# A change to a kernel

A Trainium2 kernel in raw Bass. Each change is traced through the code before it is run; then its result is given, and at the end why.

## The inputs

From the reference program:

~~~python
kernel_name = 'mk_conv_seq_d2_conv_nhwc512_r4_3c9ce2'
~~~

The reference program's inputs, by name, type and shape:

~~~text
x: float32 [4, 32, 32, 128]
L0_conv_attn_mask: float32 [16, 64, 64]
L0_conv_norm1_g: float32 [128]
L0_conv_norm1_b: float32 [128]
L0_conv_qkv_w: float32 [384, 128]
L0_conv_qkv_b: float32 [384]
L0_conv_proj_w: float32 [128, 128]
L0_conv_proj_b: float32 [128]
L0_conv_norm2_g: float32 [128]
L0_conv_norm2_b: float32 [128]
L0_conv_fc1_w: float32 [1024, 128]
L0_conv_fc1_b: float32 [1024]
L0_conv_fc2_w: float32 [128, 512]
L0_conv_fc2_b: float32 [128]
L1_conv_Wq: float32 [128, 16]
L1_conv_bq: float32 [16]
L1_conv_Wk: float32 [128, 16]
L1_conv_bk: float32 [16]
L1_conv_Wv: float32 [128, 128]
L1_conv_bv: float32 [128]
L1_conv_gamma: float32 [1]
~~~

## The kernel

This version passes the check below. Parts that the changes do not touch are left out, as marked.

~~~python
from contextlib import ExitStack
import concourse.bass as bass
import numpy as np
from concourse import mybir
F32 = mybir.dt.float32
F16 = mybir.dt.float16
BF16 = mybir.dt.bfloat16
ALU = mybir.AluOpType
ACT = mybir.ActivationFunctionType
AX = mybir.AxisListType
B, H, W, DIM = 4, 32, 32, 128
WIN, SHIFT = 8, 4
HEADS, HD = 16, 8
NWIN = (H // WIN) * (W // WIN)
WTOK = WIN * WIN
PAIRS = NWIN * B // 2
TOK = B * H * W
CHUNK = 512
CHUNKS = TOK // CHUNK
TPC = CHUNK // 128
HIDDEN = 4 * DIM
HBLK = HIDDEN // 128
CQK = DIM // 8
# ... lines 24 to 26 left out
WSCALE = 64.0
MSCALE = 256.0
VSCALE = 16.0
# ... lines 30 to 32 left out
BUFS = 4
def at(start, size):
    return bass.ds(start, size)
def build(nc, t):
    ctx = ExitStack()
    with ctx:
        def sb(name, shape, dt=F32):
            return ctx.enter_context(nc.sbuf_tensor(name, shape, dt))
        def sem(name):
            return ctx.enter_context(nc.semaphore(name))
# ... lines 43 to 52 left out
        ident = sb("ident", [128, 128])
        ident16 = sb("ident16", [128, 128], F16)
        identb = sb("identb", [128, 128], BF16)
        proj_w = sb("proj_w", [128, DIM])
        proj_ws = sb("proj_ws", [128, DIM])
        proj_w16 = sb("proj_w16", [128, 2, DIM], F16)
        proj_b = sb("proj_b", [128, DIM])
        fc1_w = sb("fc1_w", [128, 2 * HIDDEN])
        fc1_w16 = sb("fc1_w16", [128, 2, 2 * HIDDEN], F16)
        fc1_b = sb("fc1_b", [128, 2 * HBLK])
        fc1_bias = sb("fc1_bias", [128, 2 * HBLK])
        fc2_w = sb("fc2_w", [128, HBLK, DIM])
# ... lines 65 to 70 left out
        ln_const = sb("ln_const", [128, 3, TPC])
        mask_max = sb("mask_max", [128, 1])
        mask_any = sb("mask_any", [128, 1])
        x_all = sb("x_all", [128, PAIRS, DIM])
# ... lines 75 to 90 left out
        mask_f = until_mlp.enter_context(nc.sbuf_tensor("mask_f", [128, 2, NWIN, WTOK], F32))
        mask16 = until_mlp.enter_context(nc.sbuf_tensor("mask16", [128, 3, 2, NWIN, WTOK], BF16))
        xn_all = until_mlp.enter_context(nc.sbuf_tensor("xn_all", [128, PAIRS, 2, 128], F16))
        v_hi = until_mlp.enter_context(nc.sbuf_tensor("v_hi", [128, 2, HP, 2, 2, HD + 1], F16))
        v_lo = until_mlp.enter_context(nc.sbuf_tensor("v_lo", [128, 2, HP, 2, 2, HD + 1], F16))
        q_rows = until_mlp.enter_context(nc.sbuf_tensor("q_rows", [128, BUFS, HEADS, ROWS], F16))
        k_rows = until_mlp.enter_context(nc.sbuf_tensor("k_rows", [128, 2, HEADS, ROWS], F16))
# ... lines 98 to 103 stand in the diff
        rest_loaded = sem("rest_loaded")
        x_loaded = [sem(f"x_loaded{c}") for c in range(CHUNKS)]
# ... lines 106 to 113 left out
        qkv_b_ready = sem("qkv_b_ready")
        proj_w_scaled = sem("proj_w_scaled")
# ... lines 116 to 122 stand in the diff
        mask_summed = sem("mask_summed")
        mask_known = sem("mask_known")
# ... lines 125 to 130 left out
        ln_stats = sem("ln_stats")
        ln_pool = sem("ln_pool")
# ... lines 133 to 139 stand in the diff
        v_done = sem("v_done")
        rope_done = sem("rope_done")
# ... lines 142 to 161 left out
        norm_done = sem("norm_done")
        def wait(eng, s, value):
# ... lines 164 to 170 stand in the diff
        a_lo = sem("a_lo")
        a_turned = sem("a_turned")
# ... lines 173 to 195 left out
        def mlp_pool(pool):
            def rstd_of(c, u):
                pool.wait_ge(l2_stats, c * 2 + 2)
                wait(pool, l2_norm, c - 1)
                pool.tensor_tensor(veps2[:, u, :], mv2[:, u, :, 1], ln_const[:, 1, :], ALU.add).then_inc(l2_pool, 1)
                pool.tensor_tensor(nmean2[:, u, :], mv2[:, u, :, 0], ln_const[:, 2, :], ALU.mult).then_inc(l2_pool, 1)
                pool.wait_ge(l2_pool, c * 3 + 2)
                pool.tensor_tensor(rstd2[:, u, :], veps2[:, u, :], ln_const[:, 0, :], ALU.pow).then_inc(l2_pool, 1)
                pool.wait_ge(l2_pool, c * 3 + 3)
                pool.tensor_tensor(nmr2[:, u, :], nmean2[:, u, :], rstd2[:, u, :], ALU.mult).then_inc(l2_rstd, 1)
            def low_of_a(c, u):
# ... lines 207 to 209 left out
                pool.tensor_tensor(al[:, u].rearrange("p t d -> p (t d)"),
                                   a_all[:, at(c * TPC, TPC)].rearrange("p t e h d -> p (t e h d)"),
                                   ah[:, u].rearrange("p t d -> p (t d)"), ALU.subtract).then_inc(a_lo, 1)
            def residual(c, u):
                pool.wait_ge(rest_loaded, REST_LOADS)
                wait(pool, x1_ready, c - 1)
                pool.tensor_tensor(xb[:, u], x_all[:, at(c * TPC, TPC)],
                                   proj_b[:].unsqueeze(1).broadcast_to([128, TPC, DIM]), ALU.add).then_inc(xb_ready, 1)
            def body(c, u):
                if in_range(c, 0):
                    rstd_of(c, u)
                if in_range(c, -1):
                    low_of_a(c + 1, 1 - u)
                if in_range(c, -1):
                    residual(c + 1, 1 - u)
            def early(left):
# ... lines 226 to 229 left out
                if left == 1:
                    rstd_of(0, 0)
                    pool.wait_ge(fc1_w_hi, 1)
                    pool.tensor_tensor(fc1_w16[:, 1, :], w_scaled[:], fc1_w16[:, 0, :], ALU.subtract).then_inc(fc1_w_lo, 1)
# ... lines 234 to 246 left out
        def mlp_pe(pe):
# ... lines 248 to 291 left out
            def body(c, u):
                v = 1 - u
                if in_range(c, 0):
                    project(c, u)
                if in_range(c, 1):
                    for k in range(HBLK):
                        fc1(c - 1, v, k)
                        if 1 <= k < HBLK - 1:
                            fc2(c - 1, k - 1)
                if in_range(c, -1):
                    turn_a_waits(c + 1)
                if in_range(c, 1):
                    fc2(c - 1, HBLK - 2)
                if in_range(c, -1):
                    turn_a(v)
                if in_range(c, 0):
                    turn_y(c, u)
                if in_range(c, 1):
                    fc2(c - 1, HBLK - 1)
                    for k in range(TPC):
                        last = pe.matmul(ps[:, OUT_BANK, 128 * k:128 * k + 128], x1[:, v, k, :], ident[:],
                                         start=False, stop=True, skip_group_check=True)
                    last.then_inc(mlp_done, 1)
# ... lines 315 to 330 left out
        def mlp_dve(dve):
# ... lines 332 to 373 left out
            def body(c, u):
                if in_range(c, 0):
                    residual_sum(c, u)
                if in_range(c, 1):
                    hidden(c - 1, 0)
                if in_range(c, 0):
                    statistics(c, u)
                if in_range(c, 1):
                    hidden(c - 1, 1)
                if in_range(c, 0):
                    normalise(c, u)
                if in_range(c, 1):
                    hidden(c - 1, 2)
                    hidden(c - 1, 3)
                if in_range(c, -1):
                    turned_a(c + 1, 1 - u)
                if in_range(c, 0):
                    turned_y(c, u)
# ... lines 392 to 410 left out
        def mlp_act(act):
            def gate(b, k):
                act.wait_ge(gate_done, b * HBLK + k + 1)
                wait(act, h_done, b * HBLK + k - 1)
                act.activation(sg[:, k % 2, :], ps[:, GATE_BANK[k % 2], :], ACT.Silu,
                               bias=fc1_bias[:, HBLK + k:HBLK + k + 1], scale=1.0 / WSCALE).then_inc(silu_done, 1)
            def high_of_a(c, u):
                act.wait_ge(norm_done, min(c * TPC + TPC, PAIRS) if isinstance(c, int) else PAIRS)
# ... lines 419 to 423 left out
            def high_of_y(c, u):
                act.wait_ge(l2_turned, c + 1)
                act.activation(y_t[:, u, 0, :], ps[:, YT_BANK, :], ACT.Copy).then_inc(l2_hi, 1)
            def body(c, u):
                if in_range(c, 2):
                    act.wait_ge(mlp_done, c - 1)
                    act.activation(x2_all[:, :, at(c * 2 - 4, 2), :],
                                   ps[:, OUT_BANK, :].rearrange("p (w b q) -> p b w q", w=2, b=B),
                                   ACT.Identity, bias=cols[:, 0:1], scale=1.0).then_inc(x2_done, 1)
                if in_range(c, 1):
                    gate(c - 1, 0)
                    gate(c - 1, 1)
                if in_range(c, -1):
                    high_of_a(c + 1, 1 - u)
                if in_range(c, 1):
                    gate(c - 1, 2)
                    gate(c - 1, 3)
                if in_range(c, 0):
                    high_of_y(c, u)
            def early(left):
# ... lines 444 to 449 left out
                if left == 2:
                    act.wait_ge(fc1_w_scaled, 1)
                    act.activation(fc1_w16[:, 0, :], w_scaled[:], ACT.Copy).then_inc(fc1_w_hi, 1)
                if left == 1:
                    high_of_a(1, 1)
                    act.activation(fc2_ws[:].rearrange("p k d -> p (k d)"), fc2_w[:].rearrange("p k d -> p (k d)"),
                                   ACT.Copy, scale=1.0 / WSCALE).then_inc(fc2_w_ready, 1)
# ... lines 457 to 459 left out
        with ExitStack() as st:
            def tmp(name, shape, dt=F32):
                return st.enter_context(nc.sbuf_tensor(name, shape, dt))
            stats = tmp("stats", [128, CHUNKS, TPC, 6])
            mv = tmp("mv", [128, CHUNKS, TPC, 2])
            veps = tmp("veps", [128, CHUNKS, TPC])
            rstd = tmp("rstd", [128, CHUNKS, TPC])
# ... lines 467 to 475 stand in the diff
            rot = tmp("rot", [128, 2, 2, HEADS, HD])
            qk_t = tmp("qk_t", [128, 2, 2, 4, 128], F16)
            q_t2 = tmp("q_t2", [128, 2, 4, 128], F16)
            e_buf = tmp("e_buf", [128, 2, HEADS, WTOK])
# ... lines 480 to 482 left out
            S_BANK, ST_BANK, QKV_BANK, T1_BANK, T2_BANK, PV_BANK = 0, 2, 4, 5, 6, 7
            qkv_ps = ps[:, QKV_BANK, :]
            mx_ps = ps[:, S_BANK, 0:HEADS]
            v_ps = ps[:, T2_BANK, 256:256 + DIM]
            t1_ps = ps[:, T1_BANK, :].bitcast(F16).rearrange("p (a c q) -> p a c q", a=2, c=4)
            t2_ps = ps[:, T2_BANK, 0:256].bitcast(F16).rearrange("p (c q) -> p c q", c=4)
# ... lines 489 to 520 stand in the diff
            @block.sync
            def _(sp):
# ... lines 523 to 528 stand in the diff
                sp.wait_ge(keys_set, 1)
                def body(n, it, r):
                    if valid(n, -1):
                        sp.wait_ge(qt_ready, n + 2)
                        for j in range(4):
                            rows = slice(ROWS * j, ROWS * j + ROWS)
                            sp.dma_start(k_t[rows, (r + 1) % BUFS, j], qk_t[rows, (r + 1) % 2, 1]).then_inc(kz_ready[(r + 1) % 2], 16)
                steps(sp, body, nothing)
# ... lines 537 to 556 stand in the diff
                pe.wait_ge(v_set, 4)
                pe.wait_ge(rows_set, 4)
                def project(out, i, cols):
                    for n, (xs, ws) in enumerate(((0, 0), (0, 1), (1, 0))):
# ... lines 561 to 589 left out
                def turn(out, rows):
                    for c in range(4):
                        last = pe.transpose(out[:, c, :], rows[:, 4 * c:4 * c + 4, :].rearrange("p h r -> p (h r)"),
                                            ident16[:])
                    return last
                def body(n, it, r, parts):
                    u = r % 2
                    v = 1 - u
                    if valid(n, -2):
# ... lines 599 to 604 stand in the diff
                        turn(t1_ps[:, 0], q_rows[:, (r + 1) % BUFS])
                        turn(t1_ps[:, 1], k_rows[:, v]).then_inc(t1_done, 1)
                    if valid(n, 0):
# ... lines 608 to 617 stand in the diff
                        pe.wait_ge(ln_ready, CHUNKS)
                        for hp in range(HP):
                            out = pv_ps[:, hp].rearrange("p e r d -> p (e r d)")
                            for k, (p, w) in enumerate(((p_hi, v_hi), (p_hi, v_lo), (p_lo, v_hi))):
                                last = pe.matmul(out, p[:, v, 2 * hp:2 * hp + 2, :].rearrange("p h q -> p (h q)"),
                                                 w[:, v, hp].rearrange("p e r d -> p (e r d)"),
                                                 start=(k == 0 and hp == 0), stop=(k == 2), skip_group_check=True)
                        last.then_inc(pv_done, 1)
                    if valid(n, 1):
                        wait(pe, vlo_done, n - 1)
                        wait(pe, q2_ready, n)
                        project(v_ps, n - 1, slice(2 * DIM, 3 * DIM)).then_inc(v_done, 1)
                    if valid(n, 0):
# ... lines 631 to 651 stand in the diff
                    dve.memset(rows.bitcast(F32), 0.0).then_inc(rows_set, 1)
                dve.wait_ge(rows_set, 3)
                dve.memset(k_rows[:, :, :, MAXROW:MAXROW + 2], MSCALE).then_inc(rows_set, 1)
                def ln_stats_of(c):
                    dve.wait_ge(x_loaded[c], 16)
                    for k in range(TPC):
                        last = dve.bn_stats(stats[:, c, k, :], x_all[:, TPC * c + k, :])
                    last.then_inc(ln_stats, 1)
                    dve.wait_ge(ln_stats, 2 * c + 1)
                    for k in range(TPC):
                        last = dve.bn_aggr(mv[:, c, k, :], stats[:, c, k, :])
# ... lines 663 to 706 stand in the diff
                    v = 1 - u
                    if valid(n, -2):
                        dve.wait_ge(qk_done, n + 3)
                        wait(dve, r_done, n + 1)
                        x = qkv_ps[:, 0:2 * DIM].rearrange("p (a h d) -> p a h d", a=2, h=HEADS)
                        for dst, k in ((ta, 0), (tb, 1)):
# ... lines 713 to 721 stand in the diff
                            rows = slice(64 * e, 64 * e + 64)
                            last = dve.tensor_tensor(
                                v_lo[rows, u, :, e, :, 0:HD], v_ps[rows, :].rearrange("p (h r d) -> p h r d", r=2, d=HD),
                                v_hi[rows, u, :, e, :, 0:HD], ALU.subtract)
                        last.then_inc(vlo_done, 1)
                    if valid(n, 0):
                        dve.wait_ge(s_done, n + 1)
                        dve.tensor_reduce(mx_ps, ps[:, S_BANK:S_BANK + 2, :].rearrange("p b (h k) -> p (b h) k", h=8),
                                          AX.X, ALU.max).then_inc(max_done, 1)
# ... lines 731 to 733 left out
                        dve.tensor_scalar(hi, mx_ps, -1.0 / MSCALE, None, ALU.mult).then_inc(mhi_done, 1)
# ... lines 735 to 740 stand in the diff
                        dve.reciprocal(rec[:, v], pv_ps[:, :, :, 0, HD]).then_inc(rec_done, 1)
                        dve.wait_ge(rec_done, n - 2)
                        for r in range(2):
                            rows = slice(64 * r, 64 * r + 64)
                            last = dve.tensor_tensor(
                                a_all[rows, at(i, 1)].rearrange("p a e h d -> p h (a e) d"),
# ... lines 747 to 795 stand in the diff
                    if valid(n, -2):
                        act.wait_ge(r_done, n + 3)
                        copy(q_rows[:, (r + 2) % BUFS, :, 0:16].rearrange("p h (r d) -> p h r d", r=2),
                             rot[:, u, 0].unsqueeze(2).broadcast_to([128, HEADS, 2, HD]))
# ... lines 800 to 810 stand in the diff
                    if valid(n, 1):
                        act.wait_ge(v_done, n)
                        wait(act, pv_done, n - 2)
                        for e in range(2):
                            rows = slice(64 * e, 64 * e + 64)
                            last = copy(v_hi[rows, v, :, e, :, 0:HD],
                                        v_ps[rows, :].rearrange("p (h r d) -> p h r d", r=2, d=HD))
# ... lines 818 to 824 stand in the diff
                                                   (v_hi[0:64, :, :, 0, :, HD:HD + 1], WSCALE),
                                                   (v_hi[64:128, :, :, 1, :, HD:HD + 1], WSCALE))):
                    if k >= 1:
                        pool.wait_ge(v_set, k)
# ... lines 829 to 835 stand in the diff
                    pool.tensor_tensor(nmean[:, c, :], mv[:, c, :, 0], ln_const[:, 2, :], ALU.mult).then_inc(ln_pool, 1)
                    pool.wait_ge(ln_pool, 3 * c + 2)
# ... lines 838 to 882 stand in the diff
                    k = (r + 2) % BUFS
                    if valid(n, -2):
                        pool.wait_ge(rope_done, n + 3)
                        wait(pool, lo_done, n + 2)
                        pool.tensor_tensor(
                            rot[:, u].rearrange("p a h (s d) -> p (a h) s d", s=2),
                            ta[:, u].rearrange("p a h (s d) -> p (a h) s d", s=2),
                            tb[:, u].rearrange("p a h (s d) -> p (a h) s d", s=2)[:, :, ::-1, :], ALU.add)\
                            .then_inc(r_done, 1)
                    if valid(n, 2):
                        pool.wait_ge(phi_done, n - 1)
                        pool.tensor_tensor(p_lo[:, u], e_buf[:, u], p_hi[:, u], ALU.subtract).then_inc(plo_done, 1)
                    if valid(n, -2):
                        pool.wait_ge(hi_done, n + 3)
                        pool.tensor_tensor(q_rows[:, k, :, 16:24], rot[:, u, 0], q_rows[:, k, :, 0:8], ALU.subtract)
# ... lines 898 to 904 stand in the diff
        hid = sb("hid", [128, 2, CHUNK])
        mh = sb("mh", [128, 2, BT, 128], F16)
        mconst = sb("mconst", [128, 128], F16)
        val = sb("val", [128, 2, 2, BT, DIM + 4], F16)
        def mlp_steps(eng, body, pads=lambda: None):
# ... lines 910 to 964 left out
        with ExitStack() as st:
            def tmp(name, shape, dt=F32):
                return st.enter_context(nc.sbuf_tensor(name, shape, dt))
# ... lines 968 to 983 left out
            def two(bank):
# ... lines 985 to 997 left out
            def wait_low(eng, key):
                if by_vector(key):
                    eng.wait_ge(el_last, (key - TILES + BT) // 2 + 1)
                elif key >= 0:
                    eng.wait_ge(el_done, key + 1 - max(0, key - TILES + BT + 1) // 2)
            def other_half(eng, b, h, side):
                eng.wait_ge(fg_ready, fg_count(b, h))
                part = slice(512 * h, 512 * h + 512)
                rows, other = slice(64 * side, 64 * side + 64), slice(64 - 64 * side, 128 - 64 * side)
                eng.dma_start(yr[rows, b % 3, part], xr[other, b % 3, part]).then_inc(y_ready[b % 3], 16)
# ... lines 1008 to 1016 left out
            def _(pe):
# ... lines 1018 to 1029 left out
                def turn_x(b, h):
                    four_tiles(b, h, AUX, ident[:]).then_inc(xt_done, 1)
# ... lines 1032 to 1094 left out
                pe.wait_ge(x2_done, CHUNKS // 2)
                pe.wait_ge(at_ready, CHUNKS)
                project_fg(0, 0)
                pe.wait_ge(h_done, CHUNKS * HBLK)
                project_fg(1, 0)
                pe.wait_ge(x2_done, CHUNKS)
                pe.wait_ge(x1_ready, CHUNKS)
                project_fg(0, 1)
                project_fg(1, 1)
                pe.wait_ge(silu_done, CHUNKS * HBLK)
# ... lines 1105 to 1154 left out
            def _(dve):
# ... lines 1156 to 1159 left out
                def rows_of(b, h):
# ... lines 1161 to 1164 left out
                    dve.scalar_tensor_tensor(out=xr[:, b % 3, 512 * h:512 * h + 512], in0=ps[:, fg_bank(b, h), :],
                                             scalar=fg_b[:, 0:1], in1=fgh[:, count % 2, :], op0=ALU.add,
                                             op1=ALU.subtract).then_inc(fg_ready, 1)
                def low_values(b, h):
                    dve.wait_ge(v4_hi, 2 * b + h + 1)
                    dve.scalar_tensor_tensor(out=val[:, b % 2, 1, 4 * h:4 * h + 4, 0:DIM],
                                             in0=ps[:, v_bank(b, h), :].rearrange("p (n d) -> p n d", n=4),
                                             scalar=VSCALE, in1=val[:, b % 2, 0, 4 * h:4 * h + 4, 0:DIM],
                                             op0=ALU.mult, op1=ALU.subtract).then_inc(v4_ready, 1)
# ... lines 1174 to 1185 left out
                def maximum(k):
                    b, n = k // BT, k % BT
                    dve.wait_ge(s4_done, k + 1)
                    dve.tensor_reduce(mx[:, k:k + 1], two(s_bank(k)), AX.X, ALU.max, negate=True).then_inc(max4_done, 1)
# ... lines 1190 to 1200 left out
                def maxima_turned(b):
# ... lines 1202 to 1204 left out
                    dve.tensor_copy(mrows[:, b % 2, :], ps[:, AUX, :].bitcast(F16)).then_inc(mrow_ready, 1)
# ... lines 1206 to 1236 left out
                for T in range(TILES + LAG):
# ... lines 1238 to 1251 left out
                    if b < B:
                        if by_vector(T):
                            dve.wait_ge(eh_done, T + 1)
                            wait(dve, pv4_done, T - H_BUFS + 1)
                            dve.tensor_tensor(el[:, T % H_BUFS, :], e4[:, T % E_BUFS, :], eh[:, T % H_BUFS, :],
                                              ALU.subtract).then_inc(el_last, 1)
# ... lines 1258 to 1261 left out
            def _(act):
                act.wait_ge(pads_set, 10)
                def high_rows(b, h):
# ... lines 1265 to 1267 left out
                    act.activation(fgh[:, count % 2, :], ps[:, fg_bank(b, h), :], ACT.Identity, bias=fg_bm[:],
                                   scale=fg_b[:, 1:2]).then_inc(fg_hi, 1)
                def high_values(b, h):
                    act.wait_ge(v4_done, 2 * b + h + 1)
                    wait(act, pv4_done, (b - 1) * BT)
                    act.activation(val[:, b % 2, 0, 4 * h:4 * h + 4, 0:DIM],
                                   ps[:, v_bank(b, h), :].rearrange("p (n d) -> p n d", n=4), ACT.Copy,
                                   scale=VSCALE).then_inc(v4_hi, 1)
# ... lines 1276 to 1283 left out
                for T in range(TILES):
# ... lines 1285 to 1287 left out
                    act.activation(e4[:, T % E_BUFS, :], two(ST4), ACT.Exp).then_inc(exp4_done, 1)
# ... lines 1289 to 1294 left out
                    act.activation(eh[:, T % H_BUFS, :], e4[:, T % E_BUFS, :], ACT.Copy).then_inc(eh_done, 1)
            @block.gpsimd
            def _(pool):
                for T in range(TILES):
                    if not by_vector(T):
                        pool.wait_ge(eh_done, T + 1)
                        wait(pool, pv4_done, T - H_BUFS + 1)
                        pool.tensor_tensor(el[:, T % H_BUFS, :], e4[:, T % E_BUFS, :], eh[:, T % H_BUFS, :],
                                           ALU.subtract).then_inc(el_done, 1)
            @block.sync
            def _(sp):
                def store(b):
                    for j in range(3):
                        n = blocks(j)
                        sp.wait_ge(o_ready, 3 * b + j + 1)
# ... lines 1310 to 1341 left out
def kernel(**inputs):
# ... lines 1343 to 1356 left out
    mask = L0("attn_mask")
    both = np.stack([mask.transpose(1, 0, 2), mask.transpose(2, 0, 1)], 1)
    fc1_b = L0("fc1_b").reshape(2 * HBLK, 128).T
    low = np.repeat(np.array([0, 0, 1, 1, 0, 1, 0, 1], np.float32), CQK)
# ... lines 1361 to 1396 left out
~~~

## The check

Each version is built for the chip and then run in the instruction-level simulator with its race detector on. The run must end, and the outputs must be finite and agree with the reference within bounds. A version can fail by a data race, a semaphore race, a deadlock, NaN or inf, wrong values, a read of memory that it has not written, or a refusal by the build. The simulator fills memory that was never written with NaN and refuses most reads of bytes that still belong to an earlier tile. The race detector takes semaphore waits and drains, with what follows from them, as order. Queue order serves between TensorE's matmuls and transposes, except in the row-tile case below; on another engine it does not order a compute instruction's write after an earlier compute instruction's read, whatever the distance. It also counts as data races, when nothing orders them, two engines on one PSUM bank and 32-partition quadrant, reads included; two matmuls from different row tiles of one tiling mode into one bank and quadrant; and two Pool instructions in which different Q7 cores both read or both write the same 16 partitions, the cores being counted from each operand's start partition. A wait on an engine's compute instruction covers its earlier compute instructions. Most reads of SBUF or PSUM bytes last written under another tensor's name are refused, padding included.

## Change 1, to the kernel above

~~~diff
--- before.py
+++ after.py
@@ -98,6 +98,8 @@
         k_t = until_mlp.enter_context(nc.sbuf_tensor("k_t", [128, BUFS, 4, 4, 128], F16))
         ps = ctx.enter_context(nc.psum_tensor("ps", [128, 8, 512], F32))
         const_loaded = sem("const_loaded")
+        ln_loaded = sem("ln_loaded")
+        turn_loaded = sem("turn_loaded")
         qkv_loaded = sem("qkv_loaded")
         mask_loaded = sem("mask_loaded")
         attn_loaded = sem("attn_loaded")
@@ -116,7 +118,6 @@
         proj_w_hi = sem("proj_w_hi")
         proj_w_lo = sem("proj_w_lo")
         mask_hi = sem("mask_hi")
-        mask_rest = sem("mask_rest")
         mask_mid = sem("mask_mid")
         mask_lo = sem("mask_lo")
         mask_top = sem("mask_top")
@@ -133,7 +134,6 @@
         ln_rstd = sem("ln_rstd")
         ln_norm = sem("ln_norm")
         ln_hi = sem("ln_hi")
-        ln_lo = sem("ln_lo")
         ln_turned = sem("ln_turned")
         ln_ready = sem("ln_ready")
         qk_done = sem("qk_done")
@@ -164,7 +164,7 @@
             if not isinstance(value, int) or value > 0:
                 eng.wait_ge(s, value)
         block = ctx.enter_context(nc.Block())
-        REST = ((fc1_w, "fc1_w"), (fc1_b, "fc1_b"), (fc2_w, "fc2_w"), (ident, "ident"), (proj_b, "proj_b"),
+        REST = ((fc1_w, "fc1_w"), (fc1_b, "fc1_b"), (fc2_w, "fc2_w"), (proj_b, "proj_b"),
                 (cols, "cols"), (fg_w, "fg_w"), (fg_b, "fg_b"), (wv, "wv"), (bv, "bv"))
         REST_LOADS = 16 * len(REST)
         a_hi = sem("a_hi")
@@ -467,9 +467,7 @@
             nmean = tmp("nmean", [128, CHUNKS, TPC])
             nmr = tmp("nmr", [128, CHUNKS, TPC])
             warm = tmp("warm", [128, 1])
-            xn = tmp("xn", [128, 2, CHUNK])
-            xh = tmp("xh", [128, 2, CHUNK], F16)
-            xl = tmp("xl", [128, 2, CHUNK], F16)
+            xn = tmp("xn", [128, 4, CHUNK])
             mrest = tmp("mrest", [128, 2, NWIN, WTOK])
             ta = tmp("ta", [128, 2, 2, HEADS, HD])
             tb = tmp("tb", [128, 2, 2, HEADS, HD])
@@ -489,32 +487,27 @@
             pv_ps = ps[:, PV_BANK, 0:HP * 4 * (HD + 1)].rearrange("p (h e r d) -> p h e r d", h=HP, e=2, r=2)
             FIRST, LAST = -2, PAIRS + 2
             LOOP_FROM, LOOP_TO = 4, PAIRS - 4
-            EARLY = 3
-            def nothing(c):
+            LN_BANK = (PV_BANK, ST_BANK, ST_BANK + 1, PV_BANK, ST_BANK, PV_BANK, PV_BANK, PV_BANK)
+            LN_BANK_FREE = (0, 0, 0, 1, 2, 4, 6, 7)
+            def nothing(left):
                 pass
-            def peeled(body, norm, low, turn, numbers):
-                for n in numbers:
-                    c = n - FIRST + EARLY
-                    if c < CHUNKS:
-                        low(c)
+            def first_steps(body):
+                for n in range(FIRST, 0):
                     body(n, n // 2, n % BUFS)
-                    if c < CHUNKS:
-                        turn(c)
-                    if c + 1 < CHUNKS:
-                        norm(c + 1)
-            def first_steps(eng, body, norm=nothing, low=nothing, turn=nothing):
-                peeled(body, norm, low, turn, range(FIRST, 0))
-            def other_steps(eng, body, mlp_early, norm=nothing, low=nothing, turn=nothing):
-                peeled(body, norm, low, turn, range(0, LOOP_FROM))
+            def other_steps(eng, body, mlp_early):
+                for n in range(0, LOOP_FROM):
+                    body(n, n // 2, n % BUFS)
                 with eng.Fori(LOOP_FROM // BUFS, LOOP_TO // BUFS) as it:
                     for r in range(BUFS):
                         body(it * BUFS + r, it * 2 + r // 2, r)
                 for n in range(LOOP_TO, LAST + 1):
                     body(n, n // 2, n % BUFS)
                     mlp_early(LAST - n)
-            def steps(eng, body, mlp_early, **parts):
-                first_steps(eng, body, **parts)
-                other_steps(eng, body, mlp_early, **parts)
+            def steps(eng, body, mlp_early):
+                first_steps(body)
+                other_steps(eng, body, mlp_early)
+            def at_step(n, step):
+                return isinstance(n, int) and n == step
             def valid(n, lag):
                 return not isinstance(n, int) or 0 <= n - lag < PAIRS
             ATTN = ((sel33, "sel33"), (rope, "rope"), (identb, "identb"), (proj_w, "proj_w"))
@@ -523,6 +516,10 @@
                 for c in range(CHUNKS):
                     sp.dma_start(x_all[:, TPC * c:TPC * c + TPC, :],
                                  t["x"][:, TPC * c:TPC * c + TPC, :]).then_inc(x_loaded[c], 16)
+                    if c == 2:
+                        sp.wait_ge(qkv_loaded, 48)
+                        sp.wait_ge(turn_loaded, 16)
+                        sp.dma_start(mask_f[:], t["mask"]).then_inc(mask_loaded, 16)
                 for dst, name in REST:
                     sp.dma_start(dst[:], t[name]).then_inc(rest_loaded, 16)
                 sp.wait_ge(rows_set, 4)
@@ -537,20 +534,18 @@
             @block.tensor
             def _(pe):
                 def ln_turn(c):
-                    pe.wait_ge(ln_lo, c + 1)
-                    wait(pe, ln_ready, c)
-                    out = ps[:, PV_BANK, :].bitcast(F16).rearrange("p (t s q) -> p t s q", s=2, t=TPC)
-                    for s, src in enumerate((xh, xl)):
-                        for k in range(TPC):
-                            last = pe.transpose(out[:, k, s, :], src[:, c % 2, 128 * k:128 * k + 128], ident16[:])
+                    pe.wait_ge(ln_norm, c + 1)
+                    wait(pe, ln_ready, LN_BANK_FREE[c])
+                    for k in range(TPC):
+                        last = pe.transpose(ps[:, LN_BANK[c], 128 * k:128 * k + 128],
+                                            xn[:, c % 4, 128 * k:128 * k + 128], ident[:])
                     last.then_inc(ln_turned, 1)
-                pe.wait_ge(const_loaded, 32)
-                ln_turn(0)
                 pe.wait_ge(qkv_loaded, 48)
                 pe.matmul(ps[0:33, S_BANK, 0:3 * DIM], g1b1[:, 1:2].broadcast_to([128, 33]), qkv_w[:], start=True,
                           stop=True).then_inc(qkv_b_sum, 1)
-                ln_turn(1)
-                ln_turn(2)
+                pe.wait_ge(turn_loaded, 16)
+                ln_turn(0)
+                pe.wait_ge(const_loaded, 16)
                 pe.wait_ge(qkv_w_lo, 1)
                 pe.wait_ge(qkv_b_ready, 3)
                 pe.wait_ge(attn_loaded, 16 * len(ATTN))
@@ -599,6 +594,14 @@
                         wait(pe, rope_done, n + 2)
                         pe.wait_ge(ln_ready, (n + 2) // TPC + 1 if isinstance(n, int) and n < LOOP_FROM else CHUNKS)
                         project(qkv_ps[:, 0:2 * DIM], n + 2, slice(0, 2 * DIM)).then_inc(qk_done, 1)
+                    if at_step(n, -2):
+                        pe.wait_ge(mask_top, 1)
+                        pe.matmul(ps[0:1, T1_BANK, 0:1], mask_max[:], ln_const[:, 2, 0:1], start=True,
+                                  stop=True).then_inc(mask_summed, 1)
+                    if at_step(n, -1):
+                        ln_turn(2)
+                        pe.wait_ge(mask_known, 1)
+                        rest.append(pe.value_load(mask_any[0:1, 0:1].bitcast(mybir.dt.int32)))
                     if valid(n, -1):
                         wait(pe, lo_done, n + 2)
                         wait(pe, qt_ready, n + 1)
@@ -608,10 +611,19 @@
                         pe.wait_ge(kz_ready[u], it * 64 + 64)
                         wait(pe, mlo_done, n)
                         scores(qk_t[:, u, 0], k_t[:, r], it, parts).then_inc(s_done, 1)
+                    if at_step(n, 0):
+                        ln_turn(3)
+                        ln_turn(4)
+                    if at_step(n, 1):
+                        pe.wait_ge(ln_ready, 5)
+                    if at_step(n, 2):
+                        ln_turn(6)
                     if valid(n, 1):
                         wait(pe, q2_ready, n)
                         wait(pe, exp_done, n - 1)
                         scores_turned(k_t[:, (r - 1) % BUFS], q_t2[:, v], it if u else it - 1, parts).then_inc(st_done, 1)
+                    if at_step(n, 1):
+                        ln_turn(5)
                     if valid(n, 3):
                         wait(pe, plo_done, n - 2)
                         wait(pe, norm_done, n - 3)
@@ -631,21 +643,18 @@
                         wait(pe, mlo_done, n + 1)
                         wait(pe, q2_ready, n)
                         turn(t2_ps, q_rows[:, r]).then_inc(t2_done, 1)
-                def ln_turn_and_test(c):
-                    ln_turn(c)
-                    if c == EARLY:
-                        pe.wait_ge(mask_top, 1)
-                        pe.matmul(ps[0:1, S_BANK, 0:1], mask_max[:], ln_const[:, 2, 0:1], start=True,
-                                  stop=True).then_inc(mask_summed, 1)
-                first_steps(pe, lambda n, it, r: body(n, it, r, 1), turn=ln_turn_and_test)
+                    if at_step(n, -2):
+                        ln_turn(1)
+                    if at_step(n, 2):
+                        ln_turn(7)
+                rest = []
+                first_steps(lambda n, it, r: body(n, it, r, 1))
                 pe.wait_ge(mask_hi, 1)
-                pe.wait_ge(mask_known, 1)
-                rest = pe.value_load(mask_any[0:1, 0:1].bitcast(mybir.dt.int32))
-                with pe.If(rest > 0):
+                with pe.If(rest[0] > 0):
                     pe.wait_ge(mask_lo, 1)
-                    other_steps(pe, lambda n, it, r: body(n, it, r, 3), mlp_pe(pe)[1], turn=ln_turn)
-                with pe.If(rest < 1):
-                    other_steps(pe, lambda n, it, r: body(n, it, r, 1), mlp_pe(pe)[1], turn=ln_turn)
+                    other_steps(pe, lambda n, it, r: body(n, it, r, 3), mlp_pe(pe)[1])
+                with pe.If(rest[0] < 1):
+                    other_steps(pe, lambda n, it, r: body(n, it, r, 1), mlp_pe(pe)[1])
             @block.vector
             def _(dve):
                 for rows in (k_t[:, 0:2], q_rows[:], k_rows[:]):
@@ -663,44 +672,34 @@
                     last.then_inc(ln_stats, 1)
                 def ln_norm_of(c):
                     dve.wait_ge(ln_rstd, c + 1)
-                    if c >= 2:
-                        dve.wait_ge(ln_lo, c - 1)
-                        dve.wait_ge(ln_hi, c - 1)
+                    wait(dve, ln_turned, c - 3)
                     for k in range(TPC):
-                        last = dve.tensor_scalar(xn[:, c % 2, 128 * k:128 * k + 128], x_all[:, TPC * c + k, :],
+                        last = dve.tensor_scalar(xn[:, c % 4, 128 * k:128 * k + 128], x_all[:, TPC * c + k, :],
                                                  rstd[:, c, k:k + 1], nmr[:, c, k:k + 1], ALU.mult, ALU.add)
                     last.then_inc(ln_norm, 1)
+                def ln_lo_of(c):
+                    dve.wait_ge(ln_hi, c + 1)
+                    dve.tensor_tensor(xn_all[:, TPC * c:TPC * c + TPC, 1, :],
+                                      ps[:, LN_BANK[c], :].rearrange("p (t q) -> p t q", t=TPC),
+                                      xn_all[:, TPC * c:TPC * c + TPC, 0, :], ALU.subtract).then_inc(ln_ready, 1)
                 ln_stats_of(0)
                 ln_stats_of(1)
+                ln_stats_of(2)
+                ln_norm_of(0)
                 dve.wait_ge(qkv_loaded, 48)
                 dve.tensor_scalar(gains[:], g1b1[:], WSCALE, None, ALU.mult).then_inc(gains_ready, 1)
-                ln_norm_of(0)
-                ln_stats_of(2)
-                ln_norm_of(1)
-                ln_stats_of(3)
                 dve.wait_ge(qkv_b_sum, 1)
                 dve.tensor_tensor(b_sum[:], ps[0:33, S_BANK, 0:3 * DIM], qkv_b[:], ALU.add).then_inc(qkv_b_ready, 1)
-                ln_norm_of(2)
                 dve.wait_ge(qkv_b_ready, 1)
                 dve.tensor_scalar(qkv_b16[:], b_sum[:], WSCALE, None, ALU.mult).then_inc(qkv_b_ready, 1)
                 dve.wait_ge(qkv_b_ready, 2)
                 dve.scalar_tensor_tensor(out=qkv_b16[32:33, :], in0=b_sum[32:33, :], scalar=WSCALE,
                                          in1=qkv_b16[32:33, :], op0=ALU.mult, op1=ALU.subtract).then_inc(qkv_b_ready, 1)
-                dve.wait_ge(mask_hi, 1)
-                dve.tensor_tensor(mrest[:, 0], mask_f[:, 0], mask16[:, 0, 0], ALU.subtract).then_inc(mask_rest, 1)
-                ln_norm_of(3)
-                ln_stats_of(EARLY + 1)
-                def norm(c):
-                    if c == EARLY + 1:
-                        dve.wait_ge(mask_rest, 1)
-                        dve.tensor_reduce(mask_max[:], mrest[:, 0].rearrange("p w k -> p (w k)"), AX.X, ALU.max,
-                                          apply_absolute_value=True, negate=True).then_inc(mask_top, 1)
-                    if c == EARLY + 2:
-                        dve.wait_ge(mask_summed, 1)
-                        dve.tensor_copy(mask_any[0:1, :], ps[0:1, S_BANK, 0:1]).then_inc(mask_known, 1)
-                    ln_norm_of(c)
-                    if c + 1 < CHUNKS:
-                        ln_stats_of(c + 1)
+                ln_lo_of(0)
+                dve.wait_ge(mask_loaded, 16)
+                halves = mask_f[:, 0].rearrange("p w k -> p (w k)").bitcast(mybir.dt.uint16)
+                dve.tensor_reduce(mask_max[:], halves.rearrange("p (m two) -> p m two", two=2)[:, :, 0], AX.X,
+                                  ALU.max, negate=True).then_inc(mask_top, 1)
                 dve.wait_ge(attn_loaded, 16 * len(ATTN))
                 def body(n, it, r):
                     u = r % 2
@@ -713,9 +712,22 @@
                             last = dve.tensor_tensor(dst[:, u], x,
                                                      rope[:, k].unsqueeze(2).broadcast_to([128, 2, HEADS, HD]), ALU.mult)
                         last.then_inc(rope_done, 1)
+                    if at_step(n, -2):
+                        dve.wait_ge(mask_summed, 1)
+                        dve.tensor_copy(mask_any[0:1, :], ps[0:1, T1_BANK, 0:1]).then_inc(mask_known, 1)
+                    if at_step(n, -1):
+                        ln_lo_of(1)
+                        ln_stats_of(3)
+                    if at_step(n, 3):
+                        ln_lo_of(7)
                     if valid(n, -1):
                         dve.wait_ge(t1_done, n + 2)
                         dve.tensor_copy(qk_t[:, v], t1_ps).then_inc(qt_ready, 1)
+                    if at_step(n, -1):
+                        ln_lo_of(2)
+                        ln_stats_of(4)
+                        ln_stats_of(5)
+                        ln_stats_of(6)
                     if valid(n, 2):
                         dve.wait_ge(vhi_done, n - 1)
                         for e in range(2):
@@ -735,6 +747,14 @@
                         dve.wait_ge(mhi_done, n + 1)
                         dve.scalar_tensor_tensor(out=lo, in0=mx_ps, scalar=-1.0 / MSCALE, in1=hi,
                                                  op0=ALU.mult, op1=ALU.subtract).then_inc(mlo_done, 1)
+                    if at_step(n, 0):
+                        ln_lo_of(3)
+                        ln_lo_of(4)
+                        ln_stats_of(7)
+                    if at_step(n, 1):
+                        ln_lo_of(5)
+                    if at_step(n, 2):
+                        ln_lo_of(6)
                     if valid(n, 3):
                         i = n - 3
                         dve.wait_ge(pv_done, n - 2)
@@ -747,49 +767,41 @@
                                 pv_ps[rows, :, :, r, 0:HD],
                                 rec[rows, v].unsqueeze(3).broadcast_to([64, HP, 2, HD]), ALU.mult)
                         last.then_inc(norm_done, 1)
-                steps(dve, body, mlp_dve(dve)[1], norm=norm)
+                steps(dve, body, mlp_dve(dve)[1])
             @block.scalar
             def _(act):
-                for dst, name in ((ln_const, "ln_const"), (ident16, "ident16")):
-                    act.dma_start(dst[:], t[name]).then_inc(const_loaded, 16)
+                act.dma_start(ln_const[:], t["ln_const"]).then_inc(ln_loaded, 16)
                 for dst, name in ((g1b1, "g1b1"), (qkv_w, "qkv_w"), (qkv_b, "qkv_b")):
                     act.dma_start(dst[:], t[name]).then_inc(qkv_loaded, 16)
-                act.dma_start(mask_f[:], t["mask"]).then_inc(mask_loaded, 16)
+                act.dma_start(ident[:], t["ident"]).then_inc(turn_loaded, 16)
+                act.dma_start(ident16[:], t["ident16"]).then_inc(const_loaded, 16)
                 for dst, name in ATTN:
                     act.dma_start(dst[:], t[name]).then_inc(attn_loaded, 16)
                 def copy(out, in_):
                     return act.activation(out, in_, ACT.Copy)
                 def ln_hi_of(c):
-                    act.wait_ge(ln_norm, c + 1)
-                    if c >= 2:
-                        act.wait_ge(ln_turned, c - 1)
-                        act.wait_ge(ln_lo, c - 1)
-                    copy(xh[:, c % 2, :], xn[:, c % 2, :]).then_inc(ln_hi, 1)
-                def ln_turned_of(c):
                     act.wait_ge(ln_turned, c + 1)
-                    copy(xn_all[:, TPC * c:TPC * c + TPC].rearrange("p t s q -> p (t s q)"),
-                         ps[:, PV_BANK, :].bitcast(F16)).then_inc(ln_ready, 1)
+                    copy(xn_all[:, TPC * c:TPC * c + TPC, 0, :],
+                         ps[:, LN_BANK[c], :].rearrange("p (t q) -> p t q", t=TPC)).then_inc(ln_hi, 1)
+                def ln_norm_of(c):
+                    act.wait_ge(ln_rstd, c + 1)
+                    wait(act, ln_turned, c - 3)
+                    for k in range(TPC):
+                        last = act.activation(xn[:, c % 4, 128 * k:128 * k + 128], x_all[:, TPC * c + k, :],
+                                              ACT.Identity, bias=nmr[:, c, k:k + 1], scale=rstd[:, c, k:k + 1])
+                    last.then_inc(ln_norm, 1)
                 act.wait_ge(v_set, 4)
                 act.wait_ge(rows_set, 4)
                 act.activation(warm[:], v_hi[:, 0, 0, 0, 0, 0:1], ACT.Exp)
-                ln_hi_of(0)
                 act.wait_ge(gains_ready, 1)
                 act.activation(w_scaled[:, 0:3 * DIM], qkv_w[:], ACT.Identity, bias=0.0, scale=gains[:, 0:1])\
                     .then_inc(qkv_w_scaled, 1)
                 act.wait_ge(qkv_w_scaled, 1)
                 copy(qkv_w16[:, 0, :], w_scaled[:, 0:3 * DIM]).then_inc(qkv_w_hi, 1)
+                ln_hi_of(0)
+                ln_norm_of(1)
+                ln_norm_of(2)
                 ln_hi_of(1)
-                ln_turned_of(0)
-                act.wait_ge(mask_loaded, 16)
-                copy(mask16[:, 0], mask_f[:]).then_inc(mask_hi, 1)
-                ln_turned_of(1)
-                ln_hi_of(2)
-                ln_turned_of(2)
-                ln_hi_of(3)
-                act.wait_ge(attn_loaded, 16 * len(ATTN))
-                act.activation(proj_ws[:], proj_w[:], ACT.Copy, scale=WSCALE).then_inc(proj_w_scaled, 1)
-                act.wait_ge(proj_w_scaled, 1)
-                copy(proj_w16[:, 0, :], proj_ws[:]).then_inc(proj_w_hi, 1)
                 def body(n, it, r):
                     u = r % 2
                     v = 1 - u
@@ -800,11 +812,28 @@
                         wait(act, t1_done, n + 1)
                         copy(k_rows[:, u].rearrange("p h (r d) -> p h r d", d=HD)[:, :, 0:3:2, :],
                              rot[:, u, 1].unsqueeze(2).broadcast_to([128, HEADS, 2, HD])).then_inc(hi_done, 1)
+                    if at_step(n, -1):
+                        act.wait_ge(mask_loaded, 16)
+                        copy(mask16[:, 0], mask_f[:]).then_inc(mask_hi, 1)
+                        ln_norm_of(3)
+                        ln_norm_of(4)
+                        act.wait_ge(attn_loaded, 16 * len(ATTN))
+                        act.activation(proj_ws[:], proj_w[:], ACT.Copy, scale=WSCALE).then_inc(proj_w_scaled, 1)
+                        act.wait_ge(proj_w_scaled, 1)
+                        copy(proj_w16[:, 0, :], proj_ws[:]).then_inc(proj_w_hi, 1)
+                    if at_step(n, 0):
+                        ln_hi_of(3)
+                        ln_hi_of(4)
+                    if at_step(n, 2):
+                        ln_hi_of(6)
                     if valid(n, 1):
                         act.wait_ge(st_done, n)
                         wait(act, plo_done, n - 2)
                         act.activation(e_buf[:, v], ps[:, ST_BANK:ST_BANK + 2, :].rearrange("p b (h q) -> p (b h) q", h=8),
                                        ACT.Exp).then_inc(exp_done, 1)
+                    if at_step(n, 1):
+                        ln_hi_of(5)
+                        ln_norm_of(6)
                     if valid(n, 0):
                         act.wait_ge(t2_done, n + 1)
                         copy(q_t2[:, u], t2_ps).then_inc(q2_ready, 1)
@@ -818,7 +847,15 @@
                         last.then_inc(vhi_done, 1)
                         act.wait_ge(exp_done, n)
                         copy(p_hi[:, v], e_buf[:, v]).then_inc(phi_done, 1)
-                steps(act, body, mlp_act(act)[1], norm=ln_hi_of, turn=ln_turned_of)
+                    if at_step(n, -2):
+                        ln_hi_of(2)
+                    if at_step(n, 0):
+                        ln_norm_of(5)
+                    if at_step(n, 1):
+                        ln_norm_of(7)
+                    if at_step(n, 2):
+                        ln_hi_of(7)
+                steps(act, body, mlp_act(act)[1])
             @block.gpsimd
             def _(pool):
                 for k, (part, value) in enumerate(((v_hi[:], 0.0), (v_lo[:], 0.0),
@@ -829,7 +866,7 @@
                     pool.memset(part, value).then_inc(v_set, 1)
                 pool.wait_ge(v_set, 4)
                 pool.memset(k_t[:, 2:BUFS].bitcast(F32), 0.0).then_inc(keys_set, 1)
-                pool.wait_ge(const_loaded, 32)
+                pool.wait_ge(ln_loaded, 16)
                 def ln_rstd_of(c):
                     pool.wait_ge(ln_stats, 2 * c + 2)
                     pool.tensor_tensor(veps[:, c, :], mv[:, c, :, 1], ln_const[:, 1, :], ALU.add).then_inc(ln_pool, 1)
@@ -838,45 +875,12 @@
                     pool.tensor_tensor(rstd[:, c, :], veps[:, c, :], ln_const[:, 0, :], ALU.pow).then_inc(ln_pool, 1)
                     pool.wait_ge(ln_pool, 3 * c + 3)
                     pool.tensor_tensor(nmr[:, c, :], nmean[:, c, :], rstd[:, c, :], ALU.mult).then_inc(ln_rstd, 1)
-                def ln_lo_of(c):
-                    pool.wait_ge(ln_hi, c + 1)
-                    if c >= 2:
-                        pool.wait_ge(ln_turned, c - 1)
-                    pool.tensor_tensor(xl[:, c % 2, :], xn[:, c % 2, :], xh[:, c % 2, :], ALU.subtract)\
-                        .then_inc(ln_lo, 1)
                 ln_rstd_of(0)
                 ln_rstd_of(1)
-                ln_lo_of(0)
-                ln_rstd_of(2)
-                ln_lo_of(1)
                 pool.wait_ge(qkv_w_hi, 1)
                 pool.tensor_tensor(qkv_w16[:, 1, :], w_scaled[:, 0:3 * DIM], qkv_w16[:, 0, :], ALU.subtract)\
                     .then_inc(qkv_w_lo, 1)
-                ln_rstd_of(3)
-                ln_lo_of(2)
-                ln_rstd_of(EARLY + 1)
-                def norm(c):
-                    if c + 1 < CHUNKS:
-                        ln_rstd_of(c + 1)
-                    if c + 1 == CHUNKS:
-                        pool.wait_ge(proj_w_hi, 1)
-                        pool.tensor_tensor(proj_w16[:, 1, :], proj_ws[:], proj_w16[:, 0, :], ALU.subtract)\
-                            .then_inc(proj_w_lo, 1)
-                    if c == EARLY + 2:
-                        pool.wait_ge(mask_known, 1)
-                        with pool.If(pool.value_load(mask_any[0:1, 0:1].bitcast(mybir.dt.int32)) > 0):
-                            pool.tensor_tensor(mrest[:, 1].rearrange("p w k -> p (w k)"),
-                                               mask_f[:, 1].rearrange("p w k -> p (w k)"),
-                                               mask16[:, 0, 1].rearrange("p w k -> p (w k)"), ALU.subtract)\
-                                .then_inc(mask_mid, 1)
-                            pool.wait_ge(mask_mid, 1)
-                            pool.tensor_copy(mask16[:, 1].rearrange("p s w k -> p (s w k)"),
-                                             mrest[:].rearrange("p s w k -> p (s w k)")).then_inc(mask_mid, 1)
-                            pool.wait_ge(mask_mid, 2)
-                            pool.tensor_tensor(mask16[:, 2].rearrange("p s w k -> p (s w k)"),
-                                               mrest[:].rearrange("p s w k -> p (s w k)"),
-                                               mask16[:, 1].rearrange("p s w k -> p (s w k)"), ALU.subtract)\
-                                .then_inc(mask_lo, 1)
+                ln_rstd_of(2)
                 pool.wait_ge(rows_set, 4)
                 def body(n, it, r):
                     u = r % 2
@@ -898,7 +902,33 @@
                         pool.memset(q_rows[:, k, :, MAXROW:MAXROW + 2], 0.0)
                         pool.tensor_tensor(k_rows[:, u, :, 8:16], rot[:, u, 1], k_rows[:, u, :, 0:8], ALU.subtract)\
                             .then_inc(lo_done, 1)
-                steps(pool, body, mlp_pool(pool)[1], norm=norm, low=ln_lo_of)
+                    if at_step(n, -1):
+                        ln_rstd_of(3)
+                        ln_rstd_of(4)
+                        pool.wait_ge(mask_known, 1)
+                        with pool.If(pool.value_load(mask_any[0:1, 0:1].bitcast(mybir.dt.int32)) > 0):
+                            pool.wait_ge(mask_hi, 1)
+                            pool.tensor_tensor(mrest[:].rearrange("p s w k -> p (s w k)"),
+                                               mask_f[:].rearrange("p s w k -> p (s w k)"),
+                                               mask16[:, 0].rearrange("p s w k -> p (s w k)"), ALU.subtract)\
+                                .then_inc(mask_mid, 1)
+                            pool.wait_ge(mask_mid, 1)
+                            pool.tensor_copy(mask16[:, 1].rearrange("p s w k -> p (s w k)"),
+                                             mrest[:].rearrange("p s w k -> p (s w k)")).then_inc(mask_mid, 1)
+                            pool.wait_ge(mask_mid, 2)
+                            pool.tensor_tensor(mask16[:, 2].rearrange("p s w k -> p (s w k)"),
+                                               mrest[:].rearrange("p s w k -> p (s w k)"),
+                                               mask16[:, 1].rearrange("p s w k -> p (s w k)"), ALU.subtract)\
+                                .then_inc(mask_lo, 1)
+                    if at_step(n, 0):
+                        ln_rstd_of(5)
+                        ln_rstd_of(6)
+                    if at_step(n, 1):
+                        ln_rstd_of(7)
+                        pool.wait_ge(proj_w_hi, 1)
+                        pool.tensor_tensor(proj_w16[:, 1, :], proj_ws[:], proj_w16[:, 0, :], ALU.subtract)\
+                            .then_inc(proj_w_lo, 1)
+                steps(pool, body, mlp_pool(pool)[1])
         until_mlp.close()
         x2_all = sb("x2_all", [128, B, NWIN, WTOK])
         sg = sb("sg", [128, 2, CHUNK])
~~~

### Trace

1. Hunks in order.
- Semaphores: `ln_loaded` and `turn_loaded` added, `mask_rest` and `ln_lo` dropped. `ident` leaves `REST`.
- Buffers: `xn` goes to four fp32 slots; `xh` and `xl` go.
- Loop helpers: `LN_BANK`, `LN_BANK_FREE` and `at_step` replace `EARLY` and `peeled`.
- SP: the mask DMA follows x chunk 2.
- PE: fp32 LN transposes into banks 7,2,3,7,2,7,7,7; the mask sum moves to T1 (bank 5); `value_load` moves into step -1.
- DVE: normalises only chunk 0, gains `ln_lo_of`, and tests the mask through uint16 halves.
- ACT: DMA order changes; it normalises chunks 1 to 7 and copies the high half out of PSUM.
- Pool: statistics move into steps -1 to 1; the mask remainder is computed in one block.

2. Loads. `const_loaded` now counts only `ident16`, and PE waits 16. Pool waits `ln_loaded` 16 before `ln_const`. PE also reads `ln_const[:, 2, 0:1]`. Does anything order that? `mask_top` comes from DVE after `ln_norm_of(0)`, which waited `ln_rstd` 1, which Pool raised after its `ln_loaded` wait. Ordered. `ident` is read by PE, which waits `turn_loaded` 16 before `ln_turn(0)`, so the MLP uses on PE are covered too. `REST_LOADS` is computed from the tuple and shrinks with it. SP's wait for 48 and 16 depends only on DMAs that ACT issues before any wait of its own.

3. Space: `xn` is 4*512*4 = 8192 bytes; the old three were 4096+2048+2048 = 8192. No growth.

4. `xn` slots. Chunk c writes slot c%4 after `wait(act, ln_turned, c - 3)`. Chunk 4 needs 1 (chunk 0 turned) and chunk 7 needs 4 (chunk 3 turned). Both match the previous reader. `ln_norm` has two incrementing engines: DVE once, then ACT. Can they race? ACT runs `ln_hi_of(0)` first, which waits `ln_turned` 1, and PE reached that only after `ln_norm` 1. So the order is fixed. ACT reads of `x_all`, `rstd` and `nmr` follow `ln_rstd`, which follows the statistics and `x_loaded[c]`.

5. PSUM reuse. Chunk 3 in bank 7 waits `ln_ready` 1 (chunk 0 read). Chunk 4 in bank 2 waits 2 (chunk 1). Chunk 5 waits 4 (chunk 3), chunk 6 waits 6 (chunk 5), chunk 7 waits 7 (chunk 6). `ln_ready` is raised by DVE after `ln_hi` c+1, so it covers both the ACT and the DVE read, and those two reads are themselves ordered. Does `scores_turned` meet chunks 1, 2 or 4 in banks 2 and 3? Its first call is at step 1, after `pe.wait_ge(ln_ready, 5)`. The first PV matmul, at step 3, waits `ln_ready` CHUNKS. These close.

6. Legality and value of the transpose. fp32 in, fp32 out, 4*128 columns fill one 2 KiB bank. The Trainium skill's PSUM page says transposes write the input dtype uncast. `ln_lo_of` has one PSUM input and one SBUF input, writing fp16 to SBUF. High is fp16(x) and low is x minus high, as before, into `xn_all[..., 0, :]` and `[..., 1, :]`. The old rearrangement `p (t s q)` gave the same layout. Bits left set in bank 7 are cleared by `start=(k == 0 and hp == 0)`.

7. Prologue. DVE: statistics 0,1,2 reach `ln_stats` 6, norm 0, gains, bias. ACT: scaled weights, `ln_hi_of(0)`, norm 1, norm 2 (needs `ln_rstd` 3), `ln_hi_of(1)`. Pool gives `ln_rstd` 2, waits `qkv_w_hi` (ACT, earlier than its LN waits), then `ln_rstd` 3. PE turns 0, waits `qkv_w_lo` and the bias, and enters step -2. `ln_hi_of(1)` blocks ACT before its own step -2. Can PE reach `ln_turn(1)` without it? PE needs `ln_ready` 1 and `mask_top` 1; DVE supplies both using only `ln_hi` 1 and `mask_loaded`. Yes.

8. Step -2 and step -1. DVE forms rope 0, then copies the mask sum after `mask_summed`. ACT ends step -2 with `ln_hi_of(2)`, needing `ln_turned` 3. PE's step -1 projects after `rope_done` 1 and turns chunk 2 before waiting `mask_known`. DVE waits `ln_hi` 2, does statistics 3, copies T1 after `t1_done` 1, then low 2 (`ln_hi` 3) and statistics 4 to 6. Pool's `ln_rstd` 4 and 5 need `ln_stats` 8 and 10, both there. ACT's norms 3 and 4 follow those. No cycle.
The T1 write by the key turns comes after `mask_known`, so DVE's read of bank 5 is finished.

9. Step 0. PE turns 3 and 4 with `ln_norm` 4 and 5. ACT's high 3 and 4 precede its `t2_done` 1 wait; PE's T2 turn waits `mlo_done` 1, which DVE raises before `ln_lo_of(3)`. DVE then reaches `ln_ready` 5 and statistics 7. Pool raises `ln_rstd` to 7. ACT closes with norm 5.

10. Step 1. PE waits `ln_ready` 5, does `scores_turned`, then turn 5 (`ln_norm` 6). ACT does exp, high 5, norm 6 (`ln_rstd` 7), and norm 7 after Pool's `ln_rstd` 8, which needs `ln_stats` 16 from DVE step 0. DVE does low 5 after `mlo_done` 2. Pool's wait on `proj_w_hi` is met by ACT step -1.

11. Steps 2 and 3. PE's turn 6 needs `ln_norm` 7 and `ln_ready` 6. ACT does high 6 before exp; DVE low 6 needs `ln_hi` 7. PE ends step 2 with turn 7 (`ln_norm` 8, `ln_ready` 7), ACT with high 7. DVE step 3 waits `qk_done` 6, which PE gives after `ln_ready` 2, then low 7. PV at step 3 needs `ln_ready` 8, and PE's `qt_ready` waits before it do not hold low 7 back. The loop from step 4 adds nothing, as `at_step` is false for non-integers; projections there wait for CHUNKS. Chunk use before it: pair 4 at step 2 needs `ln_ready` 2, which `(n + 2) // TPC + 1` gives.

12. Mask. Does the uint16 test mean the same as the old subtraction? An fp32 value is exact in bf16 just when its low 16 bits are zero, and `[:, :, 0]` takes that half of 1024 values. The result is negated and multiplied by the same -1 constant that `nmean` uses, though its bytes come from inputs that are not printed. A zero maximum gives a zero sum; a positive one gives positive fp32 bits. Should a zero carry a sign, its int32 is negative and still satisfies `< 1`. Pool waits `mask_hi` before reading `mask16[:, 0]`; PE waits `mask_lo` in the larger branch. `mrest` is written whole before its readers, each behind `mask_mid` 1 or 2.

13. The `rest` list is filled in step -1, before either `If`. `nothing(left)` matches its one-argument call.

14. Weighing: no fault is met. The riskiest new access is `scores_turned` at step 1 over banks that held chunks 1, 2 and 4, closed by `pe.wait_ge(ln_ready, 5)`. Next is the mask sum in T1, closed by `pe.wait_ge(mask_known, 1)`. What remains is the builder's treatment of a negated uint16 reduction. The forecast is a pass.

Verdict before the run: it passes the check (chance of passing: 85 in 100).

### Result

The version passed the check. It also gave the right result on a Trainium2 chip.

## Why change 1 passed

A near version deadlocked:

~~~text
DeadlockException: Deadlock detected!
simulate(): machine quiescent with 14 timeline(s) still parked — deadlock:
  Core 0: ACT waits for PL, PL waits for ACT.
  The program has branches, so an instruction said to be still to come may never run.
  Core 0: ACT is stuck at I-3898 (EventSemaphore, just before kernel.py:790): ln_rstd (Sem141) is 7 and must be >= 8. PL I-4211 (TensorTensor, kernel.py:877) would add 1, but comes 6 instructions after I-4202, where PL is stuck.
  Core 0: PL is stuck at I-4202 (TensorTensor, kernel.py:901): hi_done (Sem152) is 4 and must be >= 5. ACT I-39
~~~

From that version to this one:

~~~diff
--- before.py
+++ after.py
@@ -924,5 +924,5 @@
                         ln_rstd_of(5)
                         ln_rstd_of(6)
-                    if at_step(n, 2):
+                    if at_step(n, 1):
                         ln_rstd_of(7)
                         pool.wait_ge(proj_w_hi, 1)
~~~

The tight place is the last chunk's normalisation on ACT. At the end of step 1 ACT runs `ln_norm_of(7)`, whose `act.wait_ge(ln_rstd, c + 1)` needs 8. Pool has reached 7 after `ln_rstd_of(6)` in step 0. The eighth comes from `ln_rstd_of(7)` under Pool's `if at_step(n, 1):`. Before it, Pool's step 1 waits `pool.wait_ge(hi_done, n + 3)`, that is 4, and ACT raises that early in its own step 1, ahead of the wait for 8. The statistics it needs, `ln_stats` 16, come from DVE's step 0.

The near version differs only in `if at_step(n, 2):`. There Pool must first pass step 2's `hi_done` wait, for 5. ACT would raise that in step 2, but is still parked at the end of step 1. The message shows exactly this ring: ACT with `ln_rstd` 7 and needing 8, Pool at I-4202 with `hi_done` 4 and needing 5, and the missing increment I-4211 six instructions after I-4202.

The rule comes from the code and the message: each engine issues its body in order, so an increment closes a cycle when it stands behind a wait for something that the engine needing it raises only after its own wait.

The trace in hindsight. The forecast was right. Step 10 decided it: it met ACT's need for `ln_rstd` 8 with Pool's step 1 and DVE's `ln_stats` 16. It left out Pool's own earlier `hi_done` wait for 4, the wait that becomes 5 and closes the ring when the block moves one step later.

Step 7 is false in "using only `ln_hi` 1 and `mask_loaded`": before those, DVE also waits for `x_loaded`, `ln_rstd` 1, `qkv_loaded` 48 and `qkv_b_sum` 1, all of which are met without ACT's `ln_hi_of(1)`.

Step 12 rested partly on inputs that are not printed. The pass settles its doubt about the negated uint16 reduction for the build and the test's mask; a mask that takes the larger branch is not run as far as the result shows.

To carry over. When per-chunk work is pinned to steps of a software pipeline over several engines, list for each wait the step in which the other engine increments, and every wait that engine must pass first in that same step. A supplier placed one step later can stand behind a wait on its own consumer.
